# A change to a kernel

A Trainium2 kernel in Tile. Each change is traced through the code before it is run; then its result is given, and at the end why.

## The inputs

The reference program's inputs, by name, type and shape:

~~~text
x: float32 [4, 512, 256]
ctx_1024: float32 [4, 1024, 256]
mask_1x1xSxS2_ik0: int32 [1, 1, 512, 1024]
L0_attn_w_qkv: float32 [256, 3072]
L0_attn_w_o: float32 [1024, 256]
L0_attn_log_p: float32 [16, 1, 1]
L0_attn_log_a: float32 [16, 1, 1]
L0_attn_w1: float32 [32, 32]
L0_attn_b1: float32 [32]
L0_attn_w2: float32 [32, 16]
L0_attn_b2: float32 [16]
L0_xattn_Wq: float32 [256, 256]
L0_xattn_Wk: float32 [256, 256]
L0_xattn_Wv: float32 [256, 256]
L0_xattn_Wo: float32 [256, 256]
L0_xattn_bo: float32 [256]
L0_ffn_Wq: float32 [256, 512]
L0_ffn_Wk: float32 [256, 512]
L0_ffn_Ws: float32 [256, 40]
L0_ffn_Wd: float32 [256, 40]
L0_ffn_Wv: float32 [5, 256, 64]
L0_ffn_Wo: float32 [5, 64, 256]
L1_attn_W_qkv: float32 [768, 256]
L1_attn_W_o: float32 [256, 256]
L1_xattn_w_q: float32 [256, 256]
L1_xattn_b_q: float32 [256]
L1_xattn_w_k: float32 [256, 256]
L1_xattn_b_k: float32 [256]
L1_xattn_w_v: float32 [256, 256]
L1_xattn_b_v: float32 [256]
L1_xattn_w_o: float32 [256, 256]
L1_xattn_b_o: float32 [256]
L1_ffn_gate_w: float32 [32, 256]
L1_ffn_gate_bias: float32 [32]
L1_ffn_w_gate: float32 [32, 128, 256]
L1_ffn_w_up: float32 [32, 128, 256]
L1_ffn_w_down: float32 [32, 256, 128]
L1_ffn_sh_gate: float32 [256, 256]
L1_ffn_sh_up: float32 [256, 256]
L1_ffn_sh_down: float32 [256, 256]
~~~

## The kernel

This version passes the check below. Parts that the changes do not touch are left out, as marked.

~~~python
from contextlib import ExitStack
import numpy as np
import concourse.bass as bass
import concourse.tile as tile
from concourse import mybir
from concourse.masks import make_identity
F32 = mybir.dt.float32
BF16 = mybir.dt.bfloat16
I32 = mybir.dt.int32
AF = mybir.ActivationFunctionType
ALU = mybir.AluOpType
AX = mybir.AxisListType
PSUM = bass.MemoryType.PSUM
P = 128
B, S, D = 4, 512, 256
NT = B * S // P
TB = S // P
SC = 1024
H = 16
FH, FE, FD = 8, 5, 64
E, NX = 32, 34
EPS = 1e-5
BIG = -float(2 ** 30)
NEG = -1e30
class Ctx:
    pass
def t_(pool, shape, dtype, tag, bufs=None):
    return pool.tile(list(shape), dtype, name=tag, tag=tag, bufs=bufs)
def layernorm_T(k, work, b, xnT):
    nc = k.nc
    mv = t_(work, [P, TB, 2], F32, "ln_mv", 2)
    for i in range(TB):
        st = t_(work, [P, 6], F32, "ln_st", 2)
        nc.vector.bn_stats(out=st, in_=k.x[:, b * TB + i, :])
        nc.vector.bn_aggr(out=mv[:, i, :], in_=st)
    rstd = t_(work, [P, TB], F32, "ln_rstd", 2)
    nc.vector.tensor_scalar(rstd, mv[:, :, 1], EPS, None, ALU.add)
    nc.gpsimd.tensor_tensor(rstd, rstd, k.mhalf[:, 0:TB], ALU.pow)
    for i in range(TB):
        xn = t_(work, [P, D], F32, "ln_xn", 2)
        nc.vector.tensor_scalar(
            xn, k.x[:, b * TB + i, :], mv[:, i, 0:1], rstd[:, i : i + 1], ALU.subtract, ALU.mult
        )
        tp = k.ps()
        for c in range(2):
            nc.tensor.transpose(tp[:, c * P : (c + 1) * P], xn[:, c * P : (c + 1) * P], k.ident)
        nc.scalar.copy(
            xnT[:, :, i * P : (i + 1) * P], tp[:, 0:256].rearrange("p (c t) -> p c t", c=2)
        )
def proj(k, out, lhsT, rhs, start=True, stop=True):
    for c in range(2):
        k.nc.tensor.matmul(
            out, lhsT=lhsT(c), rhs=rhs(c), start=start and c == 0, stop=stop and c == 1
        )
def add_to_x(k, tok, y):
    k.nc.vector.tensor_tensor(k.x[:, tok, :], k.x[:, tok, :], y, ALU.add)
def l0_attn(k, a):
    nc = k.nc
    with ExitStack() as ctx:
        wp = ctx.enter_context(k.tc.tile_pool(name="a0_w", bufs=1))
        work = ctx.enter_context(k.tc.tile_pool(name="a0_work", bufs=1))
        k.big = ctx.enter_context(k.tc.tile_pool(name="a0_big", bufs=2, space=PSUM))
        k.small = ctx.enter_context(k.tc.tile_pool(name="a0_small", bufs=4, space=PSUM))
        k.ps = lambda: t_(k.small, [P, 512], F32, "small")
        wqk = t_(wp, [P, 2, 2, 8, P], F32, "wqk")
# ... lines 66 to 80 left out
        wo = t_(wp, [P, 8, D], F32, "wo")
# ... lines 82 to 87 left out
        nc.scalar.activation(sq, sq, AF.Ln, bias=k.one[:, 0:1])
# ... lines 89 to 91 left out
        nc.scalar.activation(ker, ker, AF.Ln, bias=k.one[:, 0:1], scale=sp[:, 1:2])
# ... lines 93 to 130 left out
def l0_attn_block(k, work, b, ib, qk, v, w):
    nc = k.nc
    w1s, w1k, w2, b1, ker, kerm, wo = w
# ... lines 134 to 170 left out
    nmax = t_(work, [P, 16], F32, "nmax", 2)
# ... lines 172 to 197 left out
    den = t_(work, [P, 16], F32, "den", 2)
# ... lines 199 to 241 left out
    add_to_x(k, b * TB + ib, y[:, :D])
def heads16(k, work, prep, nk, y_rows, causal=False, mask_q=None, mask_kT=None):
    nc = k.nc
    nh, nkb = nk // 512, nk // P
    n, ng = nkb, 4 * B
    ahead = n + 2
    batch, mx, pts, avs, uns, tps, oTs = {}, {}, {}, {}, {}, {}, {}
    def scores(g, s):
        b, c = divmod(g, 4)
        qT, kT, _ = batch[b]
        qb, kh = divmod(s, nh)
        if s == 0:
            mx[g] = t_(work, [P, TB, nh, 4], F32, "mx", 3)
        w = (qb + 1) * P if causal else 512
        ps = [k.ps() for _ in range(4)]
        for h in range(4):
            nc.tensor.matmul(
                ps[h][:, :w],
                lhsT=qT[h * 32 : h * 32 + 32, c, qb * P : (qb + 1) * P],
                rhs=kT[h * 32 : h * 32 + 32, c, kh * 512 : kh * 512 + w],
                start=True, stop=not causal, tile_position=(h * 32, 0),
            )
        if causal:
            for h in range(4):
                nc.tensor.matmul(
                    ps[h][:, w - P : w], lhsT=k.identb, rhs=k.ahead, start=False, stop=True
                )
        for h in range(4):
            to = mx[g][:, qb, kh, h : h + 1]
            if mask_q is None:
                nc.vector.tensor_reduce(to, ps[h][:, :w], AX.X, ALU.max)
            else:
                junk = t_(work, [P, 512], BF16, "junk", 2)
                nc.vector.tensor_tensor_reduce(
                    out=junk, in0=ps[h], in1=mask_q[:, qb, kh * 512 : kh * 512 + 512],
                    scale=1.0, scalar=-3.0e38, op0=ALU.add, op1=ALU.max, accum_out=to,
                )
    def fold(g):
        b, c = divmod(g, 4)
        qT = batch[b][0]
# ... lines 282 to 289 left out
        tp = k.ps()
# ... lines 291 to 295 left out
    def attend(g, kb):
        b, c = divmod(g, 4)
        qT, kT, _ = batch[b]
# ... lines 299 to 301 left out
        ps = [k.ps() for _ in range(4)]
# ... lines 303 to 315 left out
        pT = t_(work, [P, 4, 512], F32, "pT", 3)
        for h in range(4):
            nc.scalar.activation(pT[:, h, :w], ps[h][:, :w], AF.Exp)
        pts[g, kb] = pT
    def output(g, kb):
        b, c = divmod(g, 4)
        v = batch[b][2]
        q0 = kb * P if causal else 0
        pT = pts.pop((g, kb))
        if kb == 0:
            avs[g] = t_(k.avp, [P, 512], F32, "av")
        for h in range(4):
            nc.tensor.matmul(
                avs[g][h * 32 : h * 32 + 32, q0:],
                lhsT=v[:, kb, (c * 4 + h) * 32 : (c * 4 + h) * 32 + 32],
                rhs=pT[:, h, : S - q0], start=kb == 0, stop=kb == nkb - 1,
                tile_position=(0, h * 32),
            )
        if kb == nkb - 1:
            uns[g] = t_(work, [P, 512], F32, "un", 2)
            nc.scalar.copy(uns[g], avs.pop(g))
    def divide(g):
        un = uns.pop(g)
        tp = k.ps()
        for qb in range(TB):
            nc.tensor.transpose(tp[:, qb * P : (qb + 1) * P], un[:, qb * P : (qb + 1) * P], k.ident)
        tp = tp.rearrange("p (x e) -> p x e", e=32)
        rec = t_(work, [P, 16, 1], F32, "rec", 2)
        nc.vector.reciprocal(rec, tp[:, :, 16:17])
        on = t_(work, [P, 16, 32], F32, "on", 2)
        nc.vector.tensor_tensor(on, tp, rec.to_broadcast([P, 16, 32]), ALU.mult)
        tps[g] = on
    def turn(g):
        b, c = divmod(g, 4)
        on = tps.pop(g)
        tp = k.ps()
        for qb in range(TB):
            nc.tensor.transpose(
                tp[:, qb * P : (qb + 1) * P],
                on[:, qb * 4 : qb * 4 + 4, :].rearrange("p h e -> p (h e)"), k.ident,
            )
        if c == 0:
            oTs[b] = t_(work, [P, 4, S], F32, "oT", 2)
        nc.scalar.copy(oTs[b][:, c, :], tp)
    def rows(b):
        oT = oTs.pop(b)
        for i in range(TB):
            y_rows(b, i, oT[:, :, i * P : (i + 1) * P])
    todo = {}
    def at(t, f, *x):
        todo.setdefault(t, []).append((f, x))
    def begin(b):
        qT, kT, v, units = prep(b)
        batch[b] = qT, kT, v
        return units
    with k.tc.manual_schedule(engines={mybir.EngineType.PE}):
        for u in begin(0):
            u()
        for g in range(ng):
            at(g * n - 1, fold, g)
            at((g + 1) * n + 1, divide, g)
            at((g + 1) * n + 2, turn, g)
            if g % 4 == 3:
                at((g + 1) * n + 3, rows, g // 4)
        for b in range(1, B):
            t0, t1 = (b - 1) * 4 * n + 1, b * 4 * n - ahead
            def spread(b=b, t0=t0, t1=t1):
                units = begin(b)
                for i, u in enumerate(units):
                    at(t0 + i * (t1 - t0) // len(units), u)
            at(t0 - 1, spread)
        for t in range(-ahead, ng * n + 4):
            if 0 <= t < ng * n:
                attend(*divmod(t, n))
            for f, x in todo.pop(t, ()):
                f(*x)
            if t + ahead < ng * n:
                scores(*divmod(t + ahead, n))
            if 1 <= t <= ng * n:
                output(*divmod(t - 1, n))
def pools16(k, ctx, name):
    wp = ctx.enter_context(k.tc.tile_pool(name=name + "_w", bufs=1))
    work = ctx.enter_context(k.tc.tile_pool(name=name + "_work", bufs=1))
    ring = ctx.enter_context(k.tc.tile_pool(name=name + "_ring", bufs=7, space=PSUM))
    k.avp = ctx.enter_context(k.tc.tile_pool(name=name + "_av", bufs=1, space=PSUM))
    k.ps = lambda: t_(ring, [P, 512], F32, "ps")
    return wp, work
def padded_v(k, wp, nb):
    out = []
    for i in range(2):
        v = t_(wp, [P, nb, 512], F32, f"v{i}")
        ve = v.rearrange("p b (h e) -> p (b h) e", e=32)
        k.nc.gpsimd.memset(ve[:, :, 17:32], 0.0)
        k.nc.gpsimd.memset(ve[:, :, 16:17], 1.0)
        out.append(v)
    return out
def heads_of(v, e):
    return v.rearrange("p a (h e) -> p a h e", e=e)
def pools(k, ctx, name):
    wp = ctx.enter_context(k.tc.tile_pool(name=name + "_w", bufs=1))
    work = ctx.enter_context(k.tc.tile_pool(name=name + "_work", bufs=1))
    k.big = ctx.enter_context(k.tc.tile_pool(name=name + "_big", bufs=3, space=PSUM))
    k.small = ctx.enter_context(k.tc.tile_pool(name=name + "_small", bufs=2, space=PSUM))
    k.ps = lambda: t_(k.small, [P, 512], F32, "small")
    return wp, work
def load(k, wp, a, name, dtype=F32, eng=None):
    w = t_(wp, a[name].shape, dtype, name)
    (eng or k.nc.sync).dma_start(out=w, in_=a[name])
    return w
def xattn(k, a, pre, masked):
    nc = k.nc
    with ExitStack() as ctx:
        wp, work = pools16(k, ctx, pre)
        wq, wk, wv, wo, bqk = (
            load(k, wp, a, pre + n) for n in ("wq", "wk", "wv", "wo", "bqk")
        )
        bv = load(k, wp, a, pre + "bv") if masked else None
        vs = padded_v(k, wp, SC // P)
        mask_q = mask_kT = None
        scale = t_(wp, [P, S], F32, "scale")
        if masked:
            mask_q, mask_kT = masks(k, wp, work, a, scale)
        else:
            nc.gpsimd.memset(scale, 0.25)
        def prep(b):
            cT = t_(work, [P, 2, SC], F32, "cT", 1)
            nc.sync.dma_start(out=cT, in_=a["ctxT"][:, b])
            xnT = t_(work, [P, 2, S], F32, "xnT", 2)
            kT = t_(work, [P, 4, SC], F32, "kT", 2)
            v = vs[b % 2]
            qT = t_(work, [P, 4, S], F32, "qT", 2)
            def keys(c, n):
                ps = k.ps()
                proj(
                    k, ps, lambda i: wk[:, i, c * P : (c + 1) * P],
                    lambda i: cT[:, i, n * 512 : (n + 1) * 512],
                )
                nc.scalar.activation(
                    kT[:, c, n * 512 : (n + 1) * 512], ps, AF.Identity, bias=bqk[:, 4 + c : 5 + c]
                )
            def values(kb):
                ps = k.ps()
                for j in range(2):
                    proj(
                        k, ps[:, j * D : (j + 1) * D],
                        lambda i: cT[:, i, (kb + j) * P : (kb + j + 1) * P], lambda i: wv[:, i, :],
                    )
                to = heads_of(v[:, kb : kb + 2, :], 32)[:, :, :, 0:16]
                of = heads_of(ps.rearrange("p (a c) -> p a c", a=2), 16)
                if masked:
                    for j in range(2):
                        nc.vector.tensor_tensor(
                            to[:, j], of[:, j], bv.rearrange("p (h e) -> p h e", e=16), ALU.add
                        )
                else:
                    nc.vector.tensor_copy(to, of)
            def queries(c):
                ps = k.ps()
                proj(k, ps, lambda i: wq[:, i, c * P : (c + 1) * P], lambda i: xnT[:, i, :])
                nc.vector.scalar_tensor_tensor(
                    qT[:, c, :], ps, bqk[:, c : c + 1], scale, ALU.add, ALU.mult
                )
            units = [lambda: layernorm_T(k, work, b, xnT)]
            units += [lambda c=c, n=n: keys(c, n) for c in range(4) for n in range(2)]
            units += [lambda kb=kb: values(kb) for kb in range(0, SC // P, 2)]
            units += [lambda c=c: queries(c) for c in range(4)]
            return qT, kT, v, units
        def y_rows(b, i, oT):
            y = k.ps()
            for c in range(4):
                nc.tensor.matmul(y[:, :D], lhsT=oT[:, c, :], rhs=wo[:, c, :], start=c == 0, stop=c == 3)
            add_to_x(k, b * TB + i, y[:, :D])
        heads16(k, work, prep, SC, y_rows, mask_q=mask_q, mask_kT=mask_kT)
def masks(k, wp, work, a, scale):
    nc = k.nc
# ... lines 491 to 495 left out
    for i in range(TB):
        mi = t_(work, [P, SC], I32, "mi", 1)
        nc.sync.dma_start(out=mi, in_=a["mask_q"][:, i, :])
        nc.vector.tensor_scalar(mask_q[:, i, :], mi, 0.0, None, ALU.is_equal)
    nc.vector.tensor_reduce(none, mask_q, AX.X, ALU.min)
    nc.vector.tensor_scalar(none, none, -BIG, BIG, ALU.mult, ALU.add)
    for i in range(TB):
        nc.vector.tensor_scalar(mask_q[:, i, :], mask_q[:, i, :], none[:, i : i + 1], None, ALU.mult)
    for i in range(0, SC // P, 2):
        mi = t_(work, [P, 2, S], I32, "mi", 1)
        nc.scalar.dma_start(out=mi, in_=a["mask_kT"][:, i : i + 2, :])
        nc.vector.tensor_scalar(mask_kT[:, i : i + 2, :], mi, 0.0, None, ALU.is_equal)
    ps = k.ps()
    for i in range(SC // P):
        nc.tensor.matmul(ps, lhsT=ones, rhs=mask_kT[:, i, :], start=i == 0, stop=i == SC // P - 1)
    nc.vector.tensor_scalar(scale, ps, SC - 0.5, 0.25, ALU.is_lt, ALU.mult)
    big = t_(work, [P, 1, S], F32, "un", 2)
    nc.vector.tensor_scalar(big[:, 0, :], scale, 4.0 * BIG, None, ALU.mult)
    nc.vector.tensor_tensor(mask_kT, mask_kT, big.to_broadcast([P, SC // P, S]), ALU.mult)
    return mask_q, mask_kT
def l0_xattn(k, a):
    xattn(k, a, "l0x_", False)
def l1_xattn(k, a):
    xattn(k, a, "l1x_", True)
def l1_attn(k, a):
    nc = k.nc
    with ExitStack() as ctx:
        wp, work = pools16(k, ctx, "l1a")
        wqk, wv, wo, tab, one16 = (
            load(k, wp, a, "l1a_" + n) for n in ("wqk", "wv", "wo", "tab", "one16")
        )
        vs = padded_v(k, wp, TB)
        def prep(b):
            xnT = t_(work, [P, 2, S], F32, "xnT", 2)
            qk = [t_(work, [P, 4, S], F32, n, 2) for n in ("qT", "kT")]
            v = vs[b % 2]
            def turned(side, c):
                t = t_(work, [P, 2, 512], F32, "rope", 2)
                for n in range(2):
                    ps = k.ps()
                    proj(
                        k, ps, lambda i: wqk[:, i, side, n, c * P : (c + 1) * P],
                        lambda i: xnT[:, i, :],
                    )
                    nc.vector.tensor_tensor(t[:, n], ps, tab[:, side, n], ALU.mult)
                if side == 0:
                    nc.gpsimd.tensor_tensor(qk[0][:, c, :], t[:, 0], t[:, 1], ALU.add)
                else:
                    nc.vector.scalar_tensor_tensor(
                        qk[1][:, c, :], t[:, 0], one16[:, 0:1], t[:, 1], ALU.add, ALU.add
                    )
            def values(i):
                ps = k.ps()
                for j in range(2):
                    proj(
                        k, ps[:, j * D : (j + 1) * D],
                        lambda c: xnT[:, c, (i + j) * P : (i + j + 1) * P], lambda c: wv[:, c, :],
                    )
                nc.scalar.copy(
                    heads_of(v[:, i : i + 2, :], 32)[:, :, :, 0:16],
                    heads_of(ps.rearrange("p (a c) -> p a c", a=2), 16),
                )
            units = [lambda: layernorm_T(k, work, b, xnT)]
            units += [lambda c=c, s=s: turned(s, c) for c in range(4) for s in range(2)]
            units += [lambda i=i: values(i) for i in range(0, TB, 2)]
            return qk[0], qk[1], v, units
        def y_rows(b, i, oT):
            y = k.ps()
            for c in range(4):
                nc.tensor.matmul(y[:, :D], lhsT=oT[:, c, :], rhs=wo[:, c, :], start=c == 0, stop=c == 3)
            add_to_x(k, b * TB + i, y[:, :D])
        heads16(k, work, prep, S, y_rows, causal=True)
def top2(k, work, g):
    nc = k.nc
    n = g.shape[1]
    shape = [P, n, FE, FE]
    this, other = g.unsqueeze(3).to_broadcast(shape), g.unsqueeze(2).to_broadcast(shape)
    beats = t_(work, shape, F32, "beats", 2)
    nc.vector.tensor_tensor(beats, other, this, ALU.is_gt)
    ties = t_(work, shape, F32, "ties", 2)
    nc.vector.tensor_tensor(ties, other, this, ALU.is_equal)
    before = k.before5.rearrange("p (a b) -> p a b", a=FE).unsqueeze(1).to_broadcast(shape)
    nc.gpsimd.tensor_tensor(ties, ties, before, ALU.mult)
    nc.gpsimd.tensor_tensor(beats, beats, ties, ALU.add)
    m = t_(work, [P, n, FE], F32, "top2", 2)
    nc.vector.tensor_reduce(m, beats, AX.X, ALU.add)
    nc.vector.tensor_scalar(m, m, 1.5, None, ALU.is_lt)
    return m
def l0_ffn(k, a):
    nc = k.nc
    with ExitStack() as ctx:
        wp, work = pools(k, ctx, "l0f")
        wqk, wg, wo = (load(k, wp, a, "l0f_" + n) for n in ("wqk", "wg", "wo"))
        k.before5 = load(k, wp, a, "before5")
        for b in range(B):
            xnT = t_(work, [P, 2, S], F32, "xnT", 2)
            layernorm_T(k, work, b, xnT)
            qT = t_(work, [P, 4, S], F32, "qT", 2)
            kT = t_(work, [P, 4, S], F32, "kT", 2)
            for c in range(4):
                ps = t_(k.big, [P, 2, 512], F32, "big")
                for side in range(2):
                    proj(
                        k, ps[:, side, :], lambda i: wqk[:, i, side, c * P : (c + 1) * P],
                        lambda i: xnT[:, i, :],
                    )
                nc.scalar.mul(qT[:, c, :], ps[:, 0, :], 0.125)
                nc.vector.tensor_copy(kT[:, c, :], ps[:, 1, :])
            v = t_(work, [P, TB, FH * FD], F32, "v", 2)
            sel = []
            for i in range(TB):
                ps = t_(k.small, [P, 512], F32, "small")
                proj(
                    k, ps[:, :400], lambda c: xnT[:, c, i * P : (i + 1) * P], lambda c: wg[:, c, :]
                )
                gx = t_(work, [P, 400], F32, "gx", 2)
                nc.scalar.copy(gx, ps[:, :400])
                m = t_(work, [P, 16, FE], F32, "sel", 6)
                nc.gpsimd.tensor_copy(m, top2(k, work, gx[:, :80].rearrange("p (h e) -> p h e", e=FE)))
                sel.append(m)
                sg = t_(work, [P, FH, FE], F32, "sg", 2)
                nc.scalar.activation(
                    sg, gx[:, :40].rearrange("p (h e) -> p h e", e=FE), AF.Sigmoid
                )
                nc.gpsimd.tensor_tensor(sg, sg, m[:, :FH], ALU.mult)
                shape = [P, FH, FD, FE]
                t = t_(work, shape, F32, "mix", 2)
                xv = gx[:, 80:].rearrange("p (e d) -> p d e", e=FE)
                for h in range(FH):
                    nc.gpsimd.tensor_tensor(
                        t[:, h], xv, sg[:, h : h + 1, :].to_broadcast([P, FD, FE]), ALU.mult
                    )
                nc.vector.tensor_reduce(
                    v[:, i, :].rearrange("p (h d) -> p h d", h=FH), t, AX.X, ALU.add
                )
            for i in range(TB):
                l0_ffn_rows(k, work, b, i, qT, kT, v, sel[i], wo)
def l0_ffn_rows(k, work, b, i, qT, kT, v, m, wo):
    nc = k.nc
    nmax = t_(work, [P, FH], F32, "nmax", 2)
    den = t_(work, [P, FH], F32, "den", 2)
    pT = t_(work, [P, FH, TB, P], F32, "pT", 2)
    for c in range(4):
        ps = t_(k.big, [P, 2, 512], F32, "big")
        for r in range(2):
            rows = slice(r * 64, r * 64 + 64)
            nc.tensor.matmul(
                ps[:, r, :], lhsT=qT[rows, c, i * P : (i + 1) * P], rhs=kT[rows, c, :],
                start=True, stop=True,
            )
        nc.vector.tensor_reduce(nmax[:, c * 2 : c * 2 + 2], ps, AX.X, ALU.max, negate=True)
        for r in range(2):
            h = c * 2 + r
            pr = t_(work, [P, 512], F32, "pr", 3)
            nc.scalar.activation(
                pr, ps[:, r, :], AF.Exp, bias=nmax[:, h : h + 1], accum_out=den[:, h : h + 1]
            )
            tp = t_(k.small, [P, 512], F32, "small")
            for j in range(TB):
                nc.tensor.transpose(tp[:, j * P : (j + 1) * P], pr[:, j * P : (j + 1) * P], k.ident)
            to = pT[:, h].rearrange("p j q -> p (j q)")
            if r:
                nc.scalar.copy(to, tp)
            else:
                nc.vector.tensor_copy(to, tp)
    av = t_(k.small, [P, 512], F32, "small")
    for h in range(FH):
        for j in range(TB):
            nc.tensor.matmul(
                av[:, h * FD : (h + 1) * FD], lhsT=pT[:, h, j, :], rhs=v[:, j, h * FD : (h + 1) * FD],
                start=j == 0, stop=j == TB - 1,
            )
    rec = t_(work, [P, FH, 1], F32, "rec", 2)
    nc.vector.reciprocal(rec[:, :, 0], den)
    o = t_(work, [P, FH, FD], F32, "o", 2)
    nc.vector.tensor_tensor(
        o, av.rearrange("p (h d) -> p h d", h=FH), rec.to_broadcast([P, FH, FD]), ALU.mult
    )
    t = t_(work, [P, FE, FD, FH], F32, "mix", 2)
    for e in range(FE):
        nc.gpsimd.tensor_tensor(
            t[:, e], o.rearrange("p h d -> p d h"),
            m[:, FH:, e : e + 1].rearrange("p h x -> p x h").to_broadcast([P, FD, FH]), ALU.mult,
        )
    z = t_(work, [P, 384], F32, "z", 2)
    nc.vector.tensor_reduce(
        z[:, : FE * FD].rearrange("p (e d) -> p e d", e=FE), t, AX.X, ALU.add
    )
    tp = t_(k.small, [P, 512], F32, "small")
    for c in range(3):
        n = min(P, FE * FD - c * P)
        nc.tensor.transpose(tp[:n, c * P : (c + 1) * P], z[:, c * P : c * P + n], k.ident)
    zT = t_(work, [P, 3, P], F32, "zT", 2)
    nc.scalar.copy(zT[:, 0:2, :], tp[:, :256].rearrange("p (c t) -> p c t", c=2))
    nc.scalar.copy(zT[:64, 2, :], tp[:64, 256:384])
    y = t_(k.small, [P, 512], F32, "small")
    for c in range(3):
        n = min(P, FE * FD - c * P)
        nc.tensor.matmul(y[:, :D], lhsT=zT[:n, c, :], rhs=wo[:n, c, :], start=c == 0, stop=c == 2)
    add_to_x(k, b * TB + i, y[:, :D])
def l1_ffn(k, a):
    nc = k.nc
    with ExitStack() as ctx:
        wp, work = pools(k, ctx, "l1f")
        dp = ctx.enter_context(k.tc.tile_pool(name="l1f_dram", bufs=1, space=bass.MemoryType.DRAM))
        gw, gb, before8 = (load(k, wp, a, "l1f_" + n) for n in ("gw", "gb", "before8"))
        xnT = t_(wp, [P, B, 2, S], F32, "xnT_all")
        w = []
        for e in range(NX):
            we = t_(wp, [P, 768], F32, f"w{e}")
            (nc.sync, nc.scalar)[e % 2].dma_start(out=we, in_=a["l1f_w"][e])
            w.append(we)
        for b in range(B):
            layernorm_T(k, work, b, xnT[:, b])
        comb = t_(dp, [E, B * S], F32, "comb")
        with k.tc.tile_pool(name="router", bufs=1) as rp:
            router(k, rp, xnT, gw, gb, before8, comb)
        for b in range(B):
            acc = t_(k.big, [P, 2, 512], F32, "big")
            for e in range(NX):
                ps = t_(k.big, [P, 2, 512], F32, "big")
                for n in range(2):
                    proj(
                        k, ps[:, n, :], lambda c: w[e][:, n * 256 + c * P : n * 256 + c * P + P],
                        lambda c: xnT[:, b, c, :],
                    )
                s = t_(work, [P, 512], F32, "silu", 2)
                nc.scalar.activation(s, ps[:, 0, :], AF.Silu)
                g = t_(work, [P, 512], F32, "gu", 3)
                nc.vector.tensor_tensor(g, ps[:, 1, :], s, ALU.mult)
                if e < E:
                    cb = t_(work, [P, 512], F32, "cb", 4)
                    nc.sync.dma_start(
                        out=cb, in_=comb[e : e + 1, b * S : (b + 1) * S].to_broadcast([P, S])
                    )
                    nc.gpsimd.tensor_tensor(g, g, cb, ALU.mult)
                for n in range(2):
                    nc.tensor.matmul(
                        acc[:, n, :], lhsT=w[e][:, 512 + n * P : 512 + (n + 1) * P], rhs=g,
                        start=e == 0, stop=e == NX - 1,
                    )
            yT = t_(work, [P, 2, 512], F32, "yT", 2)
            nc.scalar.copy(yT, acc)
            for i in range(TB):
                tp = t_(k.small, [P, 512], F32, "small")
                for n in range(2):
                    nc.tensor.transpose(
                        tp[:, n * P : (n + 1) * P], yT[:, n, i * P : (i + 1) * P], k.ident
                    )
                add_to_x(k, b * TB + i, tp[:, :D])
def router(k, rp, xnT, gw, gb, before8, comb):
    nc = k.nc
    G = 8
    sc = t_(rp, [P, NT, E], F32, "sc")
    for t in range(NT):
        ps = t_(k.small, [P, 512], F32, "small")
        proj(
            k, ps[:, :E], lambda c: xnT[:, t // TB, c, (t % TB) * P : (t % TB + 1) * P],
            lambda c: gw[:, c, :],
        )
        nc.scalar.activation(sc[:, t, :], ps[:, :E], AF.Sigmoid)
    sb = t_(rp, [P, NT, E], F32, "sb")
    nc.vector.tensor_tensor(sb, sc, gb.unsqueeze(1).to_broadcast([P, NT, E]), ALU.add)
    s4 = sb.rearrange("p t (g x) -> p (t g) x", x=4)
    hi = t_(rp, [P, NT * G, 2], F32, "hi")
    nc.vector.tensor_tensor(hi, s4[:, :, 0:2], s4[:, :, 2:4], ALU.max)
    lo = t_(rp, [P, NT * G, 2], F32, "lo")
    nc.vector.tensor_tensor(lo, s4[:, :, 0:2], s4[:, :, 2:4], ALU.min)
    first = t_(rp, [P, NT * G], F32, "first")
    nc.vector.tensor_tensor(first, hi[:, :, 0], hi[:, :, 1], ALU.max)
    second = t_(rp, [P, NT * G], F32, "second")
    nc.vector.tensor_tensor(second, hi[:, :, 0], hi[:, :, 1], ALU.min)
    l1 = t_(rp, [P, NT * G], F32, "l1")
    nc.vector.tensor_tensor(l1, lo[:, :, 0], lo[:, :, 1], ALU.max)
    nc.vector.tensor_tensor(second, second, l1, ALU.max)
    gs = t_(rp, [P, NT, G], F32, "gs")
    nc.vector.tensor_tensor(gs.rearrange("p t g -> p (t g)"), first, second, ALU.add)
    shape = [P, NT, G, G]
    this, other = gs.unsqueeze(3).to_broadcast(shape), gs.unsqueeze(2).to_broadcast(shape)
    beats = t_(rp, shape, F32, "gbeats")
    nc.vector.tensor_tensor(beats, other, this, ALU.is_gt)
    ties = t_(rp, shape, F32, "gties")
    nc.vector.tensor_tensor(ties, other, this, ALU.is_equal)
    before = before8.rearrange("p (a b) -> p a b", a=G).unsqueeze(1).to_broadcast(shape)
    nc.vector.tensor_tensor(ties, ties, before, ALU.mult)
    nc.vector.tensor_tensor(beats, beats, ties, ALU.add)
    gm = t_(rp, [P, NT * G, 1], F32, "gm")
    nc.vector.tensor_reduce(gm[:, :, 0], beats.rearrange("p t a b -> p (t a) b"), AX.X, ALU.add)
    nc.vector.tensor_scalar(gm, gm, 3.5, None, ALU.is_lt)
    nc.vector.tensor_tensor(s4, s4, gm.to_broadcast([P, NT * G, 4]), ALU.mult)
    rest = t_(rp, [P, NT, E], F32, "rest")
    for t in range(NT):
        m8 = t_(rp, [P, 8], F32, "m8", 2)
        nc.vector.max(m8, sb[:, t, :])
        nc.vector.match_replace(
            out=rest[:, t, :], in_to_replace=m8, in_values=sb[:, t, :], imm_value=NEG
        )
    nc.vector.tensor_tensor(rest, rest, sb, ALU.not_equal)
    nc.vector.tensor_tensor(rest, rest, sc, ALU.mult)
    tot = t_(rp, [P, NT, 1], F32, "tot")
    nc.vector.tensor_reduce(tot[:, :, 0], rest, AX.X, ALU.add)
    nc.vector.tensor_scalar(tot, tot, 1e-20, None, ALU.add)
    nc.vector.reciprocal(tot, tot)
    nc.vector.tensor_tensor(rest, rest, tot.to_broadcast([P, NT, E]), ALU.mult)
    nc.vector.tensor_scalar(rest, rest, 2.5, None, ALU.mult)
    cT = t_(rp, [E, B * S], F32, "cT")
    for b in range(B):
        tp = t_(k.small, [P, 512], F32, "small")
        for i in range(TB):
            nc.tensor.transpose(tp[:E, i * P : (i + 1) * P], rest[:, b * TB + i, :], k.ident)
        nc.scalar.copy(cT[:, b * S : (b + 1) * S], tp[:E, :])
    nc.sync.dma_start(out=comb, in_=cT)
LAYERS = [l0_attn, l0_xattn, l0_ffn, l1_attn, l1_xattn, l1_ffn]
def body(tc, a, out, upto=99):
# ... lines 810 to 812 left out
    with ExitStack() as ctx:
        const = ctx.enter_context(tc.tile_pool(name="const", bufs=1))
        k.const = const
        k.x = t_(const, [P, NT, D], F32, "x")
        nc.sync.dma_start(out=k.x, in_=a["x"])
        k.ident = t_(const, [P, P], F32, "ident")
        make_identity(nc, k.ident)
        k.one = t_(const, [P, 1], F32, "one")
        nc.gpsimd.memset(k.one, 1.0)
        k.mhalf = t_(const, [P, NT], F32, "mhalf")
        nc.gpsimd.memset(k.mhalf, -0.5)
        k.identb = t_(const, [P, P], BF16, "identb")
        nc.vector.tensor_copy(k.identb, k.ident)
        k.ahead = t_(const, [P, P], BF16, "ahead")
        nc.gpsimd.memset(k.ahead, 0.0)
        nc.gpsimd.affine_select(
            out=k.ahead, in_=k.ahead, compare_op=ALU.is_ge, fill=BIG, base=0,
            pattern=[[-1, P]], channel_multiplier=1,
        )
        k.behind = t_(const, [P, P], BF16, "behind")
        nc.gpsimd.memset(k.behind, 0.0)
        nc.gpsimd.affine_select(
            out=k.behind, in_=k.behind, compare_op=ALU.is_ge, fill=BIG, base=0,
            pattern=[[1, P]], channel_multiplier=-1,
        )
        k.m4 = []
        for i in range(2):
            m4 = t_(const, [P, TB, 4, 32], F32, f"m4_{i}")
            nc.gpsimd.memset(m4, 0.0)
            k.m4.append(m4)
        for f in LAYERS[:upto]:
            f(k, a)
        nc.sync.dma_start(out=out, in_=k.x)
def block_diag(w, n):
    r, c = w.shape
    out = np.zeros((n * r, n * c), w.dtype)
    for i in range(n):
        out[i * r : i * r + r, i * c : i * c + c] = w
    return out
def chunks(w):
    return w.reshape(-1, P, w.shape[-1]).transpose(1, 0, 2)
def pad_heads(w):
    w = w.reshape(-1, H, 16)
    return np.concatenate([w, np.zeros_like(w)], 2).reshape(-1, H * 32)
def lay_out(i):
    f = np.float32
    a = {}
    a["x"] = i["x"].reshape(NT, P, D).transpose(1, 0, 2)
    w = i["L0_attn_w_qkv"]
    wqk = w[:, :2048].reshape(D, 2, 4, 4, 2, 32).transpose(0, 1, 4, 2, 3, 5).reshape(D, 2048)
    a["l0a_wqk"] = chunks(wqk).reshape(P, 2, 2, 8, P)
    a["l0a_wv"] = chunks(w[:, 2048:])
    inv = f(1.0) / f(10000.0) ** (np.arange(0, 64, 2, dtype=f) / f(64))
    ang = np.outer(np.arange(S, dtype=f), inv).astype(f)
    a["l0a_cs"] = np.stack([np.tile(np.cos(ang).T, (4, 1)), np.tile(np.sin(ang).T, (4, 1))], 1)
# ... lines 868 to 871 left out
    a["l0a_b1"] = np.tile(i["L0_attn_b1"], 4)[:, None]
    a["l0a_pab"] = np.stack(
        [np.tile(i[n].reshape(-1), 8) for n in ("L0_attn_log_p", "L0_attn_log_a", "L0_attn_b2")], 1
# ... lines 875 to 887 left out
    for pre, (name, bq, bk, bo) in pads.items():
        for n in "qk":
            a[pre + "w" + n] = chunks(pad_heads(i[name + n].T))
        a[pre + "wv"] = chunks(i[name + "v"].T)
        wo = pad_heads(i[name + "o"]).T.copy()
        wo[16] = bo
        a[pre + "wo"] = chunks(wo)
        bk_ = pad_heads(bk[None]).reshape(H, 32)
        bk_[:, 16] = 1.0
        cols = [pad_heads(bq[None]).reshape(4, P).T, bk_.reshape(4, P).T]
        a[pre + "bqk"] = np.concatenate(cols, 1)
    a["l1x_bv"] = np.tile(i["L1_xattn_b_v"][None], (P, 1))
# ... lines 900 to 905 left out
    both = np.stack([eo, eo[:, :, ::-1]], 1).reshape(2, 2, D, D)
    wqk = np.stack([np.stack([pad_heads(both[s, n].T) for n in range(2)], 1) for s in range(2)], 1)
    a["l1a_wqk"] = wqk.reshape(2, P, 2, 2, 512).transpose(1, 0, 2, 3, 4)
    a["l1a_wv"] = chunks(w[512:].T)
    a["l1a_wo"] = chunks(pad_heads(i["L1_attn_W_o"]).T)
# ... lines 911 to 914 left out
    tab = np.tile(tab, (1, 4, 1)).transpose(1, 0, 2)
    a["l1a_tab"] = np.stack([tab * f(0.25), tab], 1)
    a["l1a_one16"] = np.tile(one16[0], 4)[:, None]
    wqk = np.stack([i["L0_ffn_Wq"], i["L0_ffn_Wk"]], 1)
    a["l0f_wqk"] = wqk.reshape(2, P, 2, 512).transpose(1, 0, 2, 3)
    wx = i["L0_ffn_Wv"].transpose(1, 0, 2).reshape(D, FE * FD)
    a["l0f_wg"] = chunks(np.concatenate([i["L0_ffn_Ws"], i["L0_ffn_Wd"], wx], 1))
    wo = np.zeros((384, D), f)
    wo[: FE * FD] = i["L0_ffn_Wo"].reshape(FE * FD, D)
    a["l0f_wo"] = chunks(wo)
    a["before5"] = np.tile(np.tril(np.ones((FE, FE), f), -1).reshape(1, -1), (P, 1))
    a["l1f_gw"] = chunks(i["L1_ffn_gate_w"].T)
    a["l1f_gb"] = np.tile(i["L1_ffn_gate_bias"][None], (P, 1))
    a["l1f_before8"] = np.tile(np.tril(np.ones((8, 8), f), -1).reshape(1, -1), (P, 1))
    gu, dn = [], []
    for n in ("gate", "up"):
        we = np.concatenate([i["L1_ffn_w_" + n], i["L1_ffn_sh_" + n].reshape(2, P, D)])
        gu.append(we.reshape(NX, P, 2, P).transpose(0, 3, 2, 1).reshape(NX, P, 256))
    dn = np.concatenate(
        [i["L1_ffn_w_down"].transpose(0, 2, 1), i["L1_ffn_sh_down"].T.reshape(2, P, D)]
    )
    a["l1f_w"] = np.concatenate([*gu, dn], 2)
    return {n: np.ascontiguousarray(v) for n, v in a.items()}
def build(nc, arrays, upto=99):
    a = {
        n: nc.dram_tensor(f"in_{n}", v.shape, mybir.dt.from_np(v.dtype), kind="ExternalInput").ap()
        for n, v in arrays.items()
    }
    out = nc.dram_tensor("out_0", (P, NT, D), F32, kind="ExternalOutput").ap()
    with tile.TileContext(nc) as tc:
        body(tc, a, out, upto)
def kernel(**inputs):
    import concourse.bacc as bacc
    from concourse.bass_utils import run_bass_kernel_spmd
    arrays = lay_out({n: np.asarray(v) for n, v in inputs.items()})
    nc = bacc.Bacc("TRN2", target_bir_lowering=False, num_devices=1)
    build(nc, arrays)
    r = run_bass_kernel_spmd(nc, [{f"in_{n}": v for n, v in arrays.items()}], core_ids=[0])
    y = np.asarray(r.results[0]["out_0"])
    return y.transpose(1, 0, 2).reshape(B, S, D)
~~~

## The check

Each version is built for the chip and then run in the instruction-level simulator with its race detector on. The run must end, and the outputs must be finite and agree with the reference within bounds. A version can fail by a data race, a semaphore race, a deadlock, NaN or inf, wrong values, a read of memory that it has not written, or a refusal by the build. The simulator fills memory that was never written with NaN and refuses most reads of bytes that still belong to an earlier tile. Tile gives a tile its slot at its first write; tiles of one tag take their slots in the order in which the code first writes them, while other ready work may be reordered; a deadlock over slots is found when the kernel is built.

## Change 1, to the kernel above

~~~diff
--- before.py
+++ after.py
@@ -584,115 +584,185 @@
 def l0_ffn(k, a):
     nc = k.nc
     with ExitStack() as ctx:
-        wp, work = pools(k, ctx, "l0f")
+        wp, work = pools16(k, ctx, "l0f")
         wqk, wg, wo = (load(k, wp, a, "l0f_" + n) for n in ("wqk", "wg", "wo"))
         k.before5 = load(k, wp, a, "before5")
-        for b in range(B):
+        batch, prs, dens, pts, avs, uns, os_, zs, zts = ({} for _ in range(9))
+        def prep(b):
             xnT = t_(work, [P, 2, S], F32, "xnT", 2)
-            layernorm_T(k, work, b, xnT)
             qT = t_(work, [P, 4, S], F32, "qT", 2)
             kT = t_(work, [P, 4, S], F32, "kT", 2)
-            for c in range(4):
-                ps = t_(k.big, [P, 2, 512], F32, "big")
-                for side in range(2):
-                    proj(
-                        k, ps[:, side, :], lambda i: wqk[:, i, side, c * P : (c + 1) * P],
-                        lambda i: xnT[:, i, :],
-                    )
-                nc.scalar.mul(qT[:, c, :], ps[:, 0, :], 0.125)
-                nc.vector.tensor_copy(kT[:, c, :], ps[:, 1, :])
             v = t_(work, [P, TB, FH * FD], F32, "v", 2)
-            sel = []
-            for i in range(TB):
-                ps = t_(k.small, [P, 512], F32, "small")
+            lg = t_(work, [P, TB * 16, FE], F32, "lg", 2)
+            xv = t_(work, [P, TB, FE * FD], F32, "xv", 1)
+            sg = t_(work, [P, TB, FH, FE], F32, "sg", 1)
+            sel = t_(work, [P, TB * 16, FE], F32, "sel", 2)
+            batch[b] = qT, kT, v, sel
+            def gates(i):
+                ps = k.ps()
                 proj(
                     k, ps[:, :400], lambda c: xnT[:, c, i * P : (i + 1) * P], lambda c: wg[:, c, :]
                 )
-                gx = t_(work, [P, 400], F32, "gx", 2)
-                nc.scalar.copy(gx, ps[:, :400])
-                m = t_(work, [P, 16, FE], F32, "sel", 6)
-                nc.gpsimd.tensor_copy(m, top2(k, work, gx[:, :80].rearrange("p (h e) -> p h e", e=FE)))
-                sel.append(m)
-                sg = t_(work, [P, FH, FE], F32, "sg", 2)
+                nc.scalar.copy(
+                    lg[:, i * 16 : (i + 1) * 16, :], ps[:, :80].rearrange("p (h e) -> p h e", e=FE)
+                )
+                nc.scalar.copy(xv[:, i, :], ps[:, 80:400])
+            def select():
                 nc.scalar.activation(
-                    sg, gx[:, :40].rearrange("p (h e) -> p h e", e=FE), AF.Sigmoid
-                )
-                nc.gpsimd.tensor_tensor(sg, sg, m[:, :FH], ALU.mult)
-                shape = [P, FH, FD, FE]
-                t = t_(work, shape, F32, "mix", 2)
-                xv = gx[:, 80:].rearrange("p (e d) -> p d e", e=FE)
-                for h in range(FH):
+                    sg.rearrange("p i h e -> p i (h e)"),
+                    lg.rearrange("p (i h) e -> p i (h e)", i=TB)[:, :, :40], AF.Sigmoid,
+                )
+                nc.gpsimd.tensor_copy(sel, top2(k, work, lg))
+                nc.gpsimd.tensor_tensor(
+                    sg.rearrange("p i h e -> p i (h e)"), sg.rearrange("p i h e -> p i (h e)"),
+                    sel.rearrange("p (i h) e -> p i (h e)", i=TB)[:, :, :40], ALU.mult,
+                )
+            def values(i):
+                t = t_(work, [P, FE, FH, FD], F32, "mix", 3)
+                for e in range(FE):
                     nc.gpsimd.tensor_tensor(
-                        t[:, h], xv, sg[:, h : h + 1, :].to_broadcast([P, FD, FE]), ALU.mult
+                        t[:, e],
+                        xv[:, i, e * FD : (e + 1) * FD].unsqueeze(1).to_broadcast([P, FH, FD]),
+                        sg[:, i, :, e : e + 1].to_broadcast([P, FH, FD]), ALU.mult,
                     )
                 nc.vector.tensor_reduce(
-                    v[:, i, :].rearrange("p (h d) -> p h d", h=FH), t, AX.X, ALU.add
-                )
-            for i in range(TB):
-                l0_ffn_rows(k, work, b, i, qT, kT, v, sel[i], wo)
-def l0_ffn_rows(k, work, b, i, qT, kT, v, m, wo):
-    nc = k.nc
-    nmax = t_(work, [P, FH], F32, "nmax", 2)
-    den = t_(work, [P, FH], F32, "den", 2)
-    pT = t_(work, [P, FH, TB, P], F32, "pT", 2)
-    for c in range(4):
-        ps = t_(k.big, [P, 2, 512], F32, "big")
-        for r in range(2):
-            rows = slice(r * 64, r * 64 + 64)
-            nc.tensor.matmul(
-                ps[:, r, :], lhsT=qT[rows, c, i * P : (i + 1) * P], rhs=kT[rows, c, :],
-                start=True, stop=True,
+                    v[:, i, :], t.rearrange("p e h d -> p (h d) e"), AX.X, ALU.add
+                )
+            def gate():
+                for i in range(TB):
+                    gates(i)
+                select()
+                for i in range(TB):
+                    values(i)
+            def heads(c, side):
+                ps = k.ps()
+                proj(k, ps, lambda i: wqk[:, i, side, c * P : (c + 1) * P], lambda i: xnT[:, i, :])
+                if side == 0:
+                    nc.scalar.mul(qT[:, c, :], ps, 0.125)
+                else:
+                    nc.vector.tensor_copy(kT[:, c, :], ps)
+            units = [lambda: layernorm_T(k, work, b, xnT), gate]
+            return units + [lambda c=c, s=s: heads(c, s) for c in range(4) for s in range(2)]
+        def scores(t, c):
+            b, i = divmod(t, TB)
+            qT, kT, _, _ = batch[b]
+            if c == 0:
+                dens[t] = t_(work, [P, FH], F32, "den", 3)
+            nmax = t_(work, [P, 2], F32, "nmax", 4)
+            ps = [k.ps() for _ in range(2)]
+            for r in range(2):
+                rows = slice(r * 64, r * 64 + 64)
+                nc.tensor.matmul(
+                    ps[r], lhsT=qT[rows, c, i * P : (i + 1) * P], rhs=kT[rows, c, :],
+                    start=True, stop=True,
+                )
+            prs[t, c] = t_(work, [P, 2, 512], F32, "pr", 3)
+            for r in range(2):
+                h = c * 2 + r
+                nc.vector.tensor_reduce(nmax[:, r : r + 1], ps[r], AX.X, ALU.max, negate=True)
+                nc.scalar.activation(
+                    prs[t, c][:, r], ps[r], AF.Exp, bias=nmax[:, r : r + 1],
+                    accum_out=dens[t][:, h : h + 1],
+                )
+        def turn(t, c):
+            pr = prs.pop((t, c))
+            pT = pts[t, c] = t_(work, [P, 2, TB, P], F32, "pT", 3)
+            for r in range(2):
+                tp = k.ps()
+                for j in range(TB):
+                    nc.tensor.transpose(
+                        tp[:, j * P : (j + 1) * P], pr[:, r, j * P : (j + 1) * P], k.ident
+                    )
+                to = pT[:, r].rearrange("p j q -> p (j q)")
+                if r or c % 2:
+                    nc.scalar.copy(to, tp)
+                else:
+                    nc.vector.tensor_copy(to, tp)
+        def output(t, c):
+            b, i = divmod(t, TB)
+            v = batch[b][2]
+            pT = pts.pop((t, c))
+            if c == 0:
+                avs[t] = t_(k.avp, [P, 512], F32, "av")
+            for j in range(TB):
+                for r in range(2):
+                    h = c * 2 + r
+                    nc.tensor.matmul(
+                        avs[t][r * 64 : r * 64 + 64, c * P : (c + 1) * P],
+                        lhsT=v[:, j, h * FD : (h + 1) * FD], rhs=pT[:, r, j, :],
+                        start=j == 0, stop=j == TB - 1, tile_position=(0, r * 64),
+                    )
+            if c == 3:
+                uns[t] = t_(work, [P, 512], F32, "un", 2)
+                nc.scalar.copy(uns[t], avs.pop(t))
+        def divide(t):
+            b, i = divmod(t, TB)
+            m = batch[b][3][:, i * 16 + FH : i * 16 + 16, :]
+            un = uns.pop(t)
+            tp = k.ps()
+            for c in range(4):
+                nc.tensor.transpose(tp[:, c * P : (c + 1) * P], un[:, c * P : (c + 1) * P], k.ident)
+            rec = t_(work, [P, FH, 1], F32, "rec", 2)
+            nc.vector.reciprocal(rec[:, :, 0], dens.pop(t))
+            o = t_(work, [P, FH, FD], F32, "o", 2)
+            nc.vector.tensor_tensor(
+                o, tp.rearrange("p (h d) -> p h d", h=FH), rec.to_broadcast([P, FH, FD]), ALU.mult
             )
-        nc.vector.tensor_reduce(nmax[:, c * 2 : c * 2 + 2], ps, AX.X, ALU.max, negate=True)
-        for r in range(2):
-            h = c * 2 + r
-            pr = t_(work, [P, 512], F32, "pr", 3)
-            nc.scalar.activation(
-                pr, ps[:, r, :], AF.Exp, bias=nmax[:, h : h + 1], accum_out=den[:, h : h + 1]
+            w = t_(work, [P, FE, FH, FD], F32, "mix", 3)
+            for e in range(FE):
+                nc.gpsimd.tensor_tensor(
+                    w[:, e], o, m[:, :, e : e + 1].to_broadcast([P, FH, FD]), ALU.mult
+                )
+            z = zs[t] = t_(work, [P, FE * FD], F32, "z", 2)
+            nc.vector.tensor_reduce(
+                z.rearrange("p (e d) -> p e d", e=FE), w.rearrange("p e h d -> p e d h"), AX.X, ALU.add
             )
-            tp = t_(k.small, [P, 512], F32, "small")
-            for j in range(TB):
-                nc.tensor.transpose(tp[:, j * P : (j + 1) * P], pr[:, j * P : (j + 1) * P], k.ident)
-            to = pT[:, h].rearrange("p j q -> p (j q)")
-            if r:
-                nc.scalar.copy(to, tp)
-            else:
-                nc.vector.tensor_copy(to, tp)
-    av = t_(k.small, [P, 512], F32, "small")
-    for h in range(FH):
-        for j in range(TB):
-            nc.tensor.matmul(
-                av[:, h * FD : (h + 1) * FD], lhsT=pT[:, h, j, :], rhs=v[:, j, h * FD : (h + 1) * FD],
-                start=j == 0, stop=j == TB - 1,
-            )
-    rec = t_(work, [P, FH, 1], F32, "rec", 2)
-    nc.vector.reciprocal(rec[:, :, 0], den)
-    o = t_(work, [P, FH, FD], F32, "o", 2)
-    nc.vector.tensor_tensor(
-        o, av.rearrange("p (h d) -> p h d", h=FH), rec.to_broadcast([P, FH, FD]), ALU.mult
-    )
-    t = t_(work, [P, FE, FD, FH], F32, "mix", 2)
-    for e in range(FE):
-        nc.gpsimd.tensor_tensor(
-            t[:, e], o.rearrange("p h d -> p d h"),
-            m[:, FH:, e : e + 1].rearrange("p h x -> p x h").to_broadcast([P, FD, FH]), ALU.mult,
-        )
-    z = t_(work, [P, 384], F32, "z", 2)
-    nc.vector.tensor_reduce(
-        z[:, : FE * FD].rearrange("p (e d) -> p e d", e=FE), t, AX.X, ALU.add
-    )
-    tp = t_(k.small, [P, 512], F32, "small")
-    for c in range(3):
-        n = min(P, FE * FD - c * P)
-        nc.tensor.transpose(tp[:n, c * P : (c + 1) * P], z[:, c * P : c * P + n], k.ident)
-    zT = t_(work, [P, 3, P], F32, "zT", 2)
-    nc.scalar.copy(zT[:, 0:2, :], tp[:, :256].rearrange("p (c t) -> p c t", c=2))
-    nc.scalar.copy(zT[:64, 2, :], tp[:64, 256:384])
-    y = t_(k.small, [P, 512], F32, "small")
-    for c in range(3):
-        n = min(P, FE * FD - c * P)
-        nc.tensor.matmul(y[:, :D], lhsT=zT[:n, c, :], rhs=wo[:n, c, :], start=c == 0, stop=c == 2)
-    add_to_x(k, b * TB + i, y[:, :D])
+        def experts(t):
+            z = zs.pop(t)
+            tp = k.ps()
+            for c in range(3):
+                n = min(P, FE * FD - c * P)
+                nc.tensor.transpose(tp[:n, c * P : (c + 1) * P], z[:, c * P : c * P + n], k.ident)
+            zT = zts[t] = t_(work, [P, 3, P], F32, "zT", 2)
+            nc.scalar.copy(zT[:, 0:2, :], tp[:, :256].rearrange("p (c t) -> p c t", c=2))
+            nc.scalar.copy(zT[:64, 2, :], tp[:64, 256:384])
+        def rows(t):
+            zT = zts.pop(t)
+            y = k.ps()
+            for c in range(3):
+                n = min(P, FE * FD - c * P)
+                nc.tensor.matmul(
+                    y[:, :D], lhsT=zT[:n, c, :], rhs=wo[:n, c, :], start=c == 0, stop=c == 2
+                )
+            add_to_x(k, t, y[:, :D])
+        todo = {}
+        def at(s, f, *x):
+            todo.setdefault(s, []).append((f, x))
+        n = NT * 4
+        with k.tc.manual_schedule(engines={mybir.EngineType.PE}):
+            for f in prep(0):
+                f()
+            for t in range(NT):
+                at(t * 4 + 7, divide, t)
+                at(t * 4 + 13, experts, t)
+                at(t * 4 + 15, rows, t)
+            for b in range(1, B):
+                def spread(b=b):
+                    for i, f in enumerate(prep(b)):
+                        at((b - 1) * 16 + 1 + i, f)
+                at((b - 1) * 16, spread)
+            for s in range(n + 14):
+                if s < n:
+                    scores(*divmod(s, 4))
+                for f, x in todo.pop(s, ()):
+                    f(*x)
+                if 2 <= s < n + 2:
+                    output(*divmod(s - 2, 4))
+                if 1 <= s < n + 1:
+                    turn(*divmod(s - 1, 4))
+            for s in sorted(todo):
+                for f, x in todo[s]:
+                    f(*x)
 def l1_ffn(k, a):
     nc = k.nc
     with ExitStack() as ctx:
~~~

### Trace

1. The diff, hunk by hunk.
 - `pools` becomes `pools16`: PSUM tag "ps" with 7 banks, plus "av" with 1 bank.
 - The per-batch body becomes `prep(b)`: tags xnT, qT, kT, v, lg and sel have 2 slots each, xv and sg have 1, and "mix" has 3.
 - Its units are layernorm, `gate` (gates, select, values) and eight `heads`.
 - `l0_ffn_rows` becomes `scores`, `turn`, `output`, `divide`, `experts` and `rows`, with tags den 3, nmax 4, pr 3, pT 3, and un, rec, o, z, zT 2 each.
 - A step schedule is added, with `manual_schedule` on PE: `n = 64`, and the loop runs `s` from 0 to 77.

2. PSUM. 7 + 1 = 8 banks, the full count. `output` writes `avs[t][r * 64 : r * 64 + 64, c * P : (c + 1) * P]`, with r alternating inside j. Could one group's start clear the other's bits? The Trainium skill's PSUM page says a starting matmul clears the whole bank, but only on the quadrants it writes. r=0 owns quadrants 0-1 and r=1 owns 2-3, so the interleaved groups are independent. Starting c=1 clears bits over c=0's finished columns, but their data stays and nothing accumulates there again. Closed by `start=j == 0` with c outermost.

3. Space per partition, in bytes.
 - Constants: x 16384, ident 512, three bf16 tiles 768, two m4 4096, small ones; about 21.9 thousand.
 - Weights: 8192 + 3200 + 3072 + about 128 = 14592.
 - Work: xnT 8192; qT, kT and v 49152; lg 2560; xv 5120; sg 640; sel 2560; mix 30720; pr and pT 24576; un and o 8192; z 2560; zT 3072; beats and ties 25600; top2 2560; ln_xn 2048; about 500 small; together about 168 thousand.
 - The total is about 204.5 thousand against about 208 KiB. It fits by about 8 KiB. The lines left out of `body` are not counted.

4. Layout. `un` holds partition r*64+d and column c*128+q. After the transposes in `divide`, row q has column c*128+r*64+d = h*64+d for h = 2c+r, so `"p (h d) -> p h d"` is right. `lg` puts 16 heads per row block, and `i * 16 + FH : i * 16 + 16` picks the second eight, as the old `m[:, FH:]` did. The new GpSimd operands are all SBUF tiles, and `tp` is read only by Vector or Scalar. These places give no fault.

5. Schedule arithmetic within one row block. For t=0: scores at s=0..3, `turn` at 1..4, `output` at 2..5. `uns[0]` is created at s=5. `divide` runs at 7, `experts` at 13, `rows` at 15. For t=15: divide at 67, experts at 73, rows at 75, all inside 77. In each iteration `output(s-2)` precedes `turn(s-1)`, and it takes a pT that was made one step earlier. Dictionary lookups succeed.

6. Slot reuse between batches. For b=2, `spread` runs at s=16, layernorm at 17, `gate` at 18, heads at 19..26.
 - qT/kT of batch 0: last read by scores(3, 3) at s=15, before 19.
 - v of batch 0: last read by `output(3, 3)` at s=17, before 18.
 - xv and sg of batch 1: last read by its gate at s=2.
 - sel of batch 0: `divide(3)` runs at 3*4+7 = 19 and reads `m = batch[b][3][:, i * 16 + FH : i * 16 + 16, :]`. That is after `gate` at 18.
 So the third sel tile is first written in the code one step before the last readers of the first one, with only 2 slots. Batch 1's sel was written at s=2 and is read by `divide` up to s=35, so it cannot give its slot.

7. Does this only delay, or does it close a cycle? Only PE's order is fixed by hand, so GpSimd work of `divide(3)` could in principle overtake the sel copy. In `select`, `nc.gpsimd.tensor_copy(sel, top2(k, work, lg))` needs the slot of sel[0], and so waits for the GpSimd multiplies of `divide(3)`:
 `nc.gpsimd.tensor_tensor(w[:, e], o, m[:, :, e : e + 1]...)`.
 Those write `w = t_(work, [P, FE, FH, FD], F32, "mix", 3)`. The same tag is used in `values`: `t = t_(work, [P, FE, FH, FD], F32, "mix", 3)`.

8. Order of the "mix" tag around there. At s=18, `gate` calls `values(0..3)` for batch 2, four mix tiles. At s=19, `divide(3)` makes the next one. Tiles of one tag are first written in code order, so `divide(3)`'s w comes after all four of `values`. Those read `sg[:, i, :, e : e + 1]`, and that sg was multiplied in place by `sel.rearrange(...)[:, :, :40]`, the new sel. The chain is:
 - sel[2]'s copy waits for sel[0]'s release;
 - the release waits for `divide(3)`'s multiplies;
 - they wait for their place in the mix order, behind `values` of batch 2;
 - `values` waits for sg, and sg for sel[2].
 The cycle is closed. Three mix slots do not help: the first of the four `values` tiles is already blocked on data.

9. Is an earlier exit possible? For b=1, `gate` at s=2 takes sel's second slot, which is free, so nothing blocks. For b=2, PE and Scalar can still run `gates` into lg[2], since lg[0] was last read by batch 0's select, and the transposes of `divide(3)` can go on. None of these frees sel[0], so no reordering of ready work breaks the loop. b=3 has the same shape: gate at s=34, `divide(7)` at s=35.

10. Remaining places. zT rows 64..127 of chunk 2 are never written, but `lhsT=zT[:n, c, :]` uses n=64 there. `den` has 3 slots: den[t] is written from 4t and read at 4t+7, so at most two are live when a new one starts. No other fault was found.

11. Weighing. The slot cycle through sel and "mix" at batch 2 follows from the stated slot rules and holds on every schedule. It is met while the kernel is being built, before any value or race could be seen. The forecast is a deadlock over slots found by the build.

Verdict before the run: it deadlocks (chance of passing: 4 in 100).

### Result

The version deadlocked.

~~~text
DeadlockException: Deadlock detected!
Tile ln_xn_16115 (needed by I-16116, InstTensorScalarPtr from kernel.py::41) is waiting for a slot of tag 'ln_xn' (without tag= or offset=, a tile's tag is its name) of pool 'l0f_work' (bufs=2); all of that tag's slots are held by ln_xn_16103, ln_xn_16109.
Tile sel_15280 (needed by I-15422, InstTensorCopy from kernel.py::615) is waiting for a slot of tag 'sel' (without tag= or offset=, a tile's tag is its name) of pool 'l0f_work' (bufs=2); all of that tag's slots are held by sel_14445, sel_14596.
If the tiles on a line above must be live at the same time, raise bufs= for their tag or give some of them another tag.
  line 1021, in kernel: build(nc, arrays)
  line 1014, in build: with tile.TileContext(nc) as tc:
~~~

## Trying a fix

Steps 6 to 8 found this: I-15422 is batch 2's copy into sel_15280; sel_14445 and sel_14596 belong to batches 0 and 1. The ln_xn line, I-16116, is a later layernorm whose transposes queue behind stalled PE work. A third sel slot lets batch 2's copy proceed.

~~~diff
--- before.py
+++ after.py
@@ -597,5 +597,5 @@
             xv = t_(work, [P, TB, FE * FD], F32, "xv", 1)
             sg = t_(work, [P, TB, FH, FE], F32, "sg", 1)
-            sel = t_(work, [P, TB * 16, FE], F32, "sel", 2)
+            sel = t_(work, [P, TB * 16, FE], F32, "sel", 3)
             batch[b] = qT, kT, v, sel
             def gates(i):
~~~

Batch 2 takes the free third slot. Batch 3 needs sel of batch 0 at s=34, long after divide(3) at s=19, so every reuse of sel follows its last reader in code order. The other tags keep that order: z is read at 4t+13 and its slot reused at 4t+15. The slot adds 1280 bytes, about 205.8 of 213 thousand. A numerical or race fault hidden by the deadlock remains the main risk. Chance of passing: 88 in 100.

The patched version passed the check.

The pass confirms that a third `sel` slot frees batch 2's copy and that the check finds no other deadlock, race or wrong value behind it; the patched version was not run on a chip. That the `ln_xn` wait followed from stalled PE work is inferred. The patch opens the cycle, keeps the schedule of the change and gives up 1280 bytes per partition.

## Why change 1 failed

The deciding rule is Tile's: a tile takes its slot at its first write, and tiles of one tag are first written in code order. Before the change, `l0_ffn` called `l0_ffn_rows` for every row block of a batch before the next batch's `sel` was written, so each reader of a reused slot came earlier in the code.

On a chip. The build stops while the instructions are being ordered, so no program exists and nothing reaches a chip.

The trace in hindsight. Steps 6 to 8 decided it and hold. The `sel` wait in the message confirms step 6; the "mix" link of step 8 is not printed there and is read from the code. Step 3 left out unprinted lines of `body`; the patched version passes, so the tiles fit even with one more `sel` slot. Step 9's question of an earlier exit is settled by the message. The trace did not foresee the waiting `ln_xn` tile, likely a consequence.

To carry over. When a change prefetches the next batch's units into a pipelined schedule, compare, for each tag, the step of the first write that has to reuse a slot (the third tile's, with two slots) with the step of the last read of the tile that holds it. If the write comes first, look for a cycle: does that read wait for that write, through data, through an engine's fixed order or through the order of another tag?
